# A change to a kernel

A Trainium2 kernel in Tile. Each change is traced through the code before it is run; then its result is given, and at the end why.

## The inputs

The reference program's inputs, by name, type and shape:

~~~text
x: float32 [4, 512, 256]
ctx_2048: float32 [4, 1024, 512]
mask_S_fk1: float32 [512]
mask_S_fk0: float32 [512]
L0_xattn_Wq: float32 [256, 1024]
L0_xattn_Wk: float32 [512, 1024]
L0_xattn_Wv: float32 [512, 1024]
L0_xattn_Wo: float32 [1024, 256]
L0_xattn_bo: float32 [256]
L0_xattn_token_indices_A: int32 [2]
L0_xattn_token_indices_B: int32 [2]
L1_xattn_wq: float32 [256, 256]
L1_xattn_wk: float32 [512, 64]
L1_xattn_wv: float32 [512, 64]
L1_xattn_wo: float32 [256, 256]
L1_xattn_norm_w: float32 [256]
L2_xattn_Wq: float32 [256, 1024]
L2_xattn_Wk: float32 [512, 1024]
L2_xattn_Wv: float32 [512, 1024]
L2_xattn_Wo: float32 [1024, 256]
L2_xattn_bo: float32 [256]
L2_xattn_token_indices_A: int32 [2]
L2_xattn_token_indices_B: int32 [2]
L3_xattn_Wq: float32 [256, 1024]
L3_xattn_Wk: float32 [512, 1024]
L3_xattn_Wv: float32 [512, 1024]
L3_xattn_Wo: float32 [1024, 256]
L3_xattn_bo: float32 [256]
L3_xattn_token_indices_A: int32 [2]
L3_xattn_token_indices_B: int32 [2]
~~~

## The kernel

This version passes the check below.

~~~python
from contextlib import ExitStack
import concourse.bass as bass
import concourse.tile as tile
from concourse import mybir
from concourse.masks import make_identity
from concourse._compat import with_exitstack
FP = mybir.dt.float32
BF = mybir.dt.bfloat16
I32 = mybir.dt.int32
AF = mybir.ActivationFunctionType
ALU = mybir.AluOpType
AX = mybir.AxisListType
PSUM = bass.MemoryType.PSUM
P = 128
B, S, C = 4, 512, 256
T, CT = 1024, 512
NI = S // P
NT = T // P
KC = C // P
KT = CT // P
EPS = 1e-5
SUPPRESS = 20.0
class Group:
    def __init__(self, **kw):
        self.__dict__.update(kw)
        self.masked = self.l != 1
        self.width = 64 if self.masked else 32
        self.base = 0 if self.masked else 64 * self.h
        self.rows = [slice(self.base + j * self.width, self.base + (j + 1) * self.width) for j in range(2)]
        self.name = f"{self.l}_{self.b}_{self.u}"
def units(b):
    out = []
    for l in range(4):
        for u in range(8):
            out.append(
                Group(l=l, b=b, u=u, p=u, r=u // 2, h=u % 2, first=u == 0, last=u == 7)
            )
    return out
def order():
    streams = [units(0) + units(2), units(1) + units(3)]
    at, out, ended, gq_ended = [0, 0], [], {}, -9
    def ready(s):
        if at[s] == len(streams[s]):
            return False
        g, n = streams[s][at[s]], len(out)
        if g.first and g.l > 0 and n < ended[g.l - 1, g.b] + (4 if g.l == 1 else 3):
            return False
        return not (g.first and g.l == 1 and n < gq_ended + 2)
    while any(at[s] < len(streams[s]) for s in range(2)):
        want = sorted(range(2), key=lambda s: at[s] + (8.5 if s else 0))
        s = next((s for s in want if ready(s)), None)
        if s == 1 and at[1] == 0 and at[0] < 8:
            s = None
        if s is None:
            out.append(None)
            continue
        g = streams[s][at[s]]
        if g.last:
            ended[g.l, g.b] = len(out)
            if g.l == 1:
                gq_ended = len(out)
        out.append(g)
        at[s] += 1
    return out
@with_exitstack
def kernel_body(ctx: ExitStack, tc: tile.TileContext, a: dict, out: bass.AP):
    nc = tc.nc
    def pool(name, **kw):
        return ctx.enter_context(tc.tile_pool(name=name, bufs=1, **kw))
    sb = pool("sb")
    ps = pool("ps", space=PSUM)
    def t_(shape, tag, name, bufs=1, dtype=FP):
        return sb.tile(shape, dtype, tag=tag, name=name, bufs=bufs)
    ps_all = ps.tile([P, 4, 1024], FP, tag="ps", name="ps")
    places = [0, 1, 2, 3]
    class Place:
        def __init__(self):
            self.n = places.pop(0)
            self.ap = ps_all[:, self.n, :]
        def back(self):
            places.append(self.n)
    st_all = t_([P, 2, NT + 1, 2 * S], "st", "st")
    def st_slot(n):
        return st_all[:, n // (NT + 1), n % (NT + 1), :]
    ctx.enter_context(tc.manual_schedule())
    ident = t_([P, P], "ident", "ident")
    make_identity(nc, ident)
    ones = t_([P, P], "ones", "ones")
    nc.vector.memset(ones, 1.0)
    eps = t_([P, 1], "eps", "eps")
    nc.vector.memset(eps, EPS)
    sel = t_([P, 4, 32], "sel", "sel")
    nc.vector.tensor_copy(
        sel, ident.rearrange("p (g d) -> p g d", d=32)[:, :, 16:17].to_broadcast([P, 4, 32])
    )
    def one_row(j):
        t = ident[:, j : j + 1]
        return t
    part = t_([P, 5], "part", "part")
    for n in range(3):
        nc.vector.tensor_tensor(part[:, n : n + 1], one_row(n), one_row(3 + n), ALU.add)
        nc.vector.tensor_tensor(part[:, n : n + 1], part[:, n : n + 1], one_row(64 + n), ALU.add)
        nc.vector.tensor_tensor(part[:, n : n + 1], part[:, n : n + 1], one_row(67 + n), ALU.add)
    for n in range(2):
        nc.vector.reduce_sum(part[:, 3 + n : 4 + n], ident[:, 3 * n : 3 * n + 3], axis=AX.X)
        rest = t_([P, 1], "rest", f"rest{n}")
        nc.vector.reduce_sum(rest, ident[:, 64 + 3 * n : 64 + 3 * n + 3], axis=AX.X)
        nc.vector.tensor_tensor(part[:, 3 + n : 4 + n], part[:, 3 + n : 4 + n], rest, ALU.add)
    aug_q = t_([P, S], "aug_q", "aug_q", dtype=BF)
    aug_k = {}
    def load_masks():
        def st_tile(name, shape, _n=[8]):
            _n[0] += 1
            return st_slot(_n[0])[:, 0 : shape[1]]
        m = st_tile("mask", (P, S))
        nc.vector.memset(m, 0.0)
        for j in range(2):
            for n, name in enumerate(("mask_S_fk1", "mask_S_fk0")):
                nc.sync.dma_start(
                    out=m[64 * j + 3 * n : 64 * j + 3 * n + 3, :], in_=a[name].partition_broadcast(3)
                )
        nc.vector.tensor_scalar(m, m, 1.0, SUPPRESS, ALU.subtract, ALU.mult)
        total = st_tile("mask_total", (P, S))
        nc.vector.memset(total, 0.0)
        for n in range(3):
            low = st_tile(f"mask_bf{n}", (P, S)).bitcast(BF)[:, 0:S]
            nc.vector.tensor_copy(low, m)
            wide = st_tile(f"mask_wide{n}", (P, S))
            nc.vector.tensor_copy(wide, low)
            nc.vector.scalar_tensor_tensor(
                total, wide, part[:, n : n + 1], total, ALU.mult, ALU.add
            )
            if n < 2:
                nc.vector.tensor_tensor(m, m, wide, ALU.subtract)
        nc.vector.tensor_copy(aug_q, total)
    def make_keys(l):
        idx_i = t_([P, 4], "idx_i", f"idx_i{l}", dtype=I32)
        for j, n in enumerate("AB"):
            nc.sync.dma_start(
                out=idx_i[:, 2 * j : 2 * j + 2],
                in_=a[f"L{l}_xattn_token_indices_{n}"].partition_broadcast(P),
            )
        idx = t_([P, 4], "idx", f"idx{l}")
        wrap = t_([P, 4], "wrap", f"wrap{l}")
        nc.vector.tensor_copy(idx, idx_i)
        nc.vector.tensor_scalar(wrap, idx, 0.0, float(T), ALU.is_lt, ALU.mult)
        nc.vector.tensor_tensor(idx, idx, wrap, ALU.add)
        key = st_slot(15)
        nc.gpsimd.iota(
            key, pattern=[[1, T]], base=0, channel_multiplier=0, allow_small_or_imprecise_dtypes=True
        )
        at = []
        for j in range(2):
            t = st_slot(16 + j)
            nc.vector.tensor_scalar(t, key, idx[:, 2 * j : 2 * j + 1], None, ALU.is_equal)
            nc.vector.scalar_tensor_tensor(
                t, key, idx[:, 2 * j + 1 : 2 * j + 2], t, ALU.is_equal, ALU.max
            )
            at.append(t)
        nc.vector.scalar_tensor_tensor(at[0], at[1], 0.5, at[0], ALU.is_lt, ALU.mult)
        nc.vector.tensor_scalar(at[0], at[0], part[:, 3:4], None, ALU.mult)
        aug_k[l] = t_([P, T], f"aug_k{l}", f"aug_k{l}", dtype=BF)
        nc.vector.scalar_tensor_tensor(
            aug_k[l], at[1], part[:, 4:5], at[0], ALU.mult, ALU.add
        )
    columns = {}
    def load_column(name):
        t = t_([P, KC], "col" + name, "col" + name)
        nc.sync.dma_start(out=t, in_=a[name].rearrange("(k p) -> p k", p=P))
        columns[name] = t
    xs, ctx_t = {}, {}
    def new_state(l, b):
        xs[l, b] = t_([P, KC, S], "x", f"x_{l}_{b}", bufs=5)
        return xs[l, b]
    def load_parts(b, first):
        at_slot = [-1]
        def raw_tile(name, shape):
            if not first:
                return t_(list(shape), "stage", name)
            at_slot[0] += 1
            return st_slot(at_slot[0]).rearrange("p (i c) -> p i c", i=shape[1])
        def part_x():
            raw = raw_tile(f"xraw{b}", (P, NI, C))
            nc.sync.dma_start(out=raw, in_=a["x"][b].rearrange("(i p) c -> p i c", p=P))
            def rest():
                x = new_state(0, b)
                w = Place()
                m = w.ap
                for kc in range(KC):
                    for i in range(NI):
                        nc.tensor.transpose(
                            m[:, kc * S + i * P : kc * S + (i + 1) * P],
                            raw[:, i, kc * P : (kc + 1) * P], ident,
                        )
                return lambda: (nc.scalar.copy(x, m.rearrange("p (k q) -> p k q", q=S)), w.back())
            return rest
        def part_ctx(n):
            if n == 0:
                ctx_t[b] = t_([P, KT, T], "ctx", f"ctx{b}", bufs=3)
            raw = raw_tile(f"craw_{b}_{n}", (P, 2, CT))
            nc.sync.dma_start(
                out=raw,
                in_=a["ctx_2048"][b, 2 * n * P : 2 * (n + 1) * P, :].rearrange("(t p) c -> p t c", p=P),
            )
            def rest():
                w = Place()
                m = w.ap
                for k in range(KT):
                    for i in range(2):
                        nc.tensor.transpose(
                            m[:, (2 * k + i) * P : (2 * k + i + 1) * P],
                            raw[:, i, k * P : (k + 1) * P], ident,
                        )
                def evacuate():
                    nc.scalar.copy(
                        ctx_t[b][:, :, 2 * n * P : 2 * (n + 1) * P],
                        m.rearrange("p (k q) -> p k q", q=2 * P),
                    )
                    w.back()
                return evacuate
            return rest
        return [lambda n=n: part_ctx(n) for n in range(4)] + [part_x]
    def w_tile(g, n, kk, bufs):
        return t_([P, kk, P], f"w{n}", f"w{n}_{g.name}", bufs=bufs)
    def load_k(g):
        if g.masked or g.first:
            g.wk = load_kv(g, "k")
    def load_kv(g, n):
        w = w_tile(g, n, KT, 2)
        if g.masked:
            nc.sync.dma_start(
                out=w,
                in_=a[f"L{g.l}_xattn_W{n}"][:, g.p * P : (g.p + 1) * P].rearrange("(k p) c -> p k c", p=P),
            )
        else:
            nc.gpsimd.memset(w, 0.0)
            for k in range(KT):
                nc.sync.dma_start(
                    out=w[:, k, :].rearrange("p (g d) -> p g d", d=32)[:, :, 0:16],
                    in_=a[f"L1_xattn_w{n}"][k * P : (k + 1) * P, :].rearrange("p (g d) -> p g d", d=16),
                )
        return w
    def load_qvo(g):
        if g.masked or g.first:
            g.wv = load_kv(g, "v")
        if g.masked:
            cols = slice(g.p * P, (g.p + 1) * P)
            g.wq = w_tile(g, "q", KC, 2)
            nc.sync.dma_start(
                out=g.wq, in_=a[f"L{g.l}_xattn_Wq"][:, cols].rearrange("(k p) c -> p k c", p=P)
            )
            g.wo = t_([P, C], "wo", f"wo_{g.name}", bufs=5)
            nc.sync.dma_start(out=g.wo, in_=a[f"L{g.l}_xattn_Wo"][cols, :])
        elif g.h == 0:
            g.wq = w_tile(g, "q", KC, 2)
            nc.gpsimd.memset(g.wq, 0.0)
            for k in range(KC):
                nc.sync.dma_start(
                    out=g.wq[:, k, :].rearrange("p (g d) -> p g d", d=32)[:, :, 0:16],
                    in_=a["L1_xattn_wq"][k * P : (k + 1) * P, :].rearrange(
                        "p (g r d) -> p g r d", r=4, d=16
                    )[:, :, g.r, :],
                )
        else:
            g.wo = t_([P, C], "wo", f"wo_{g.name}", bufs=5)
            nc.gpsimd.memset(g.wo, 0.0)
            for i in range(4):
                at = 64 * i + 16 * g.r
                nc.sync.dma_start(out=g.wo[32 * i : 32 * i + 16, :], in_=a["L1_xattn_wo"][at : at + 16, :])
    gq = {}
    def k_half(g, n):
        if n == 0:
            g.kt = t_([P, T], "kt" if g.masked else "kt1", f"kt_{g.name}", bufs=2 if g.masked else 1)
        w = Place()
        m = w.ap[:, 0:512]
        for k in range(KT):
            nc.tensor.matmul(
                m, lhsT=g.wk[:, k, :], rhs=ctx_t[g.b][:, k, n * 512 : (n + 1) * 512],
                start=(k == 0), stop=(k == KT - 1),
            )
        return lambda: (nc.scalar.copy(g.kt[:, n * 512 : (n + 1) * 512], m), w.back())
    def v_half(g, n):
        if n == 0:
            g.v = t_([P, NT, P], "v" if g.masked else "v1", f"v_{g.name}", bufs=2 if g.masked else 1)
        w = Place()
        m = w.ap[:, 0:512]
        for t in range(4):
            for k in range(KT):
                nc.tensor.matmul(
                    m[:, t * P : (t + 1) * P],
                    lhsT=ctx_t[g.b][:, k, (4 * n + t) * P : (4 * n + t + 1) * P], rhs=g.wv[:, k, :],
                    start=(k == 0), stop=(k == KT - 1),
                )
        def evacuate():
            nc.scalar.copy(g.v[:, 4 * n : 4 * n + 4, :], m.rearrange("p (t q) -> p t q", q=P))
            w.back()
            if not g.masked:
                v = g.v.rearrange("p t (g d) -> p t g d", d=32)
                nc.vector.memset(v[:, 4 * n : 4 * n + 4, :, 16:17], 1.0)
        return evacuate
    def project_q(g):
        g.qt = t_([P, S], "qt" if g.masked else "qt1", f"qt_{g.name}", bufs=2 if g.masked else 1)
        x = xs[g.l, g.b] if g.masked else gq[g.b, "xn"]
        w = Place()
        m = w.ap[:, 0:S]
        for k in range(KC):
            nc.tensor.matmul(m, lhsT=g.wq[:, k, :], rhs=x[:, k, :], start=(k == 0), stop=(k == KC - 1))
        return lambda: (nc.scalar.mul(g.qt, m, 0.125 if g.masked else 0.25), w.back())
    def reciprocal_rows(out_, in_, room):
        turned = room[:, 0:S]
        short = t_([P, S // 32, 1], "short", f"short{len(turns)}")
        turns.append(0)
        nc.vector.transpose(turned, in_)
        nc.vector.reciprocal(short, turned.rearrange("p (c r) -> p c r", r=32)[:, :, 0:1])
        nc.vector.transpose(
            out_.rearrange("p (c r) -> p c r", r=32), short.to_broadcast([P, S // 32, 32])
        )
    turns = []
    def norm_square(b):
        gq[b, "xn"] = t_([P, KC, S], "xn", f"xn{b}")
        nc.scalar.activation(gq[b, "xn"], xs[1, b], AF.Square)
    def rms_norm(b, room):
        x, xn, nw = xs[1, b], gq[b, "xn"], columns["L1_xattn_norm_w"]
        w = Place()
        m = w.ap[:, 0:S]
        for k in range(KC):
            nc.tensor.matmul(m, lhsT=ones, rhs=xn[:, k, :], start=(k == 0), stop=(k == KC - 1))
        def evacuate():
            inv = t_([P, S], "stage", f"inv{b}")
            nc.scalar.activation(inv, m, AF.Sqrt, bias=eps, scale=1.0 / C)
            w.back()
            reciprocal_rows(inv, inv, room)
            for k in range(KC):
                nc.vector.scalar_tensor_tensor(
                    xn[:, k, :], x[:, k, :], nw[:, k : k + 1], inv, ALU.mult, ALU.mult
                )
        return evacuate
    def scores(g):
        g.st = [st_slot((NT + 1) * g.ring + t) for t in range(NT)]
        g.mx = st_slot((NT + 1) * g.ring + NT)
        for t in range(NT):
            w = Place()
            m = w.ap
            keys = slice(t * P, (t + 1) * P)
            for j in range(2):
                nc.tensor.matmul(
                    m[:, j * S : (j + 1) * S], lhsT=g.kt[g.rows[j], keys], rhs=g.qt[g.rows[j], :],
                    start=True, stop=not g.masked,
                )
            if g.masked:
                for j in range(2):
                    nc.tensor.matmul(
                        m[:, j * S : (j + 1) * S], lhsT=aug_k[g.l][g.rows[j], keys],
                        rhs=aug_q[g.rows[j], :], start=False, stop=True,
                    )
            if not g.masked and t in (2, 5):
                nc.vector.tensor_copy(g.st[t], m)
            else:
                nc.scalar.copy(g.st[t], m)
            w.back()
            if t:
                nc.vector.tensor_tensor(g.mx, g.st[0] if t == 1 else g.mx, g.st[t], ALU.max)
    def attend(g, blocks=range(NT)):
        if blocks[0] == 0:
            g.place = Place()
            g.po, g.psum = g.place.ap[:, 0:S], g.place.ap[:, S : 2 * S]
        for t in blocks:
            for j in range(2):
                nc.tensor.matmul(
                    g.po[g.rows[j], :], lhsT=g.v[:, t, g.rows[j]], rhs=g.st[t][:, j * S : (j + 1) * S],
                    start=(t == 0), stop=(t == NT - 1),
                )
    def keep_out(g):
        half = slice(g.base, g.base + 64)
        if g.h == 0:
            gq[g.b, "o"] = t_([P, S], "o1", f"o1_{g.name}")
        nc.scalar.copy(gq[g.b, "o"][half, :], g.po[half, :])
        if g.h == 0:
            g.place.back()
    def sums(g):
        if g.masked:
            for j in range(2):
                nc.tensor.matmul(
                    g.psum[g.rows[j], :], lhsT=ones[:, 0:64], rhs=g.acc[:, j * S : (j + 1) * S],
                    start=True, stop=True,
                )
        else:
            nc.tensor.matmul(
                g.psum, lhsT=sel.rearrange("p g d -> p (g d)"), rhs=gq[g.b, "o"], start=True, stop=True
            )
    def max_rows(g):
        w = Place()
        m = w.ap
        for n in range(2 * NI):
            nc.tensor.transpose(m[:, n * P : (n + 1) * P], g.mx[:, n * P : (n + 1) * P], ident)
        g.mcol = t_([P, 2 * NI], "mcol", f"mcol_{g.name}", bufs=2)
        nc.vector.tensor_reduce(g.mcol, m.rearrange("p (n k) -> p n k", k=P), AX.X, ALU.max)
        w.back()
    def max_everywhere(g):
        g.mb_place = Place()
        g.mb = g.mb_place.ap
        for n in range(2 * NI):
            nc.tensor.transpose(
                g.mb[:, n * P : (n + 1) * P], g.mcol[:, n : n + 1].to_broadcast([P, P]), ident
            )
    def exponentials(g, t):
        st = g.st[t]
        nc.vector.tensor_tensor(st, st, g.mb, ALU.subtract)
        if t == NT - 1:
            g.mb_place.back()
        nc.scalar.activation(st, st, AF.Exp)
        if not g.masked or t == 0:
            return
        g.acc = g.mx
        if t < g.now:
            running_sum(g, t)
    def running_sum(g, t):
        nc.gpsimd.tensor_tensor(g.acc, g.st[0] if t == 1 else g.acc, g.st[t], ALU.add)
    def rest_of_sum(g, behind):
        if g.now < NT:
            gate = t_([P, 1], "gate", f"gate_{g.name}")
            nc.gpsimd.tensor_copy(gate, behind.mx[:, 0:1])
        for t in range(g.now, NT):
            running_sum(g, t)
    def normalise(g):
        if not g.masked and g.h == 0:
            return
        g.ot = t_([P, S], "ot", f"ot_{g.name}")
        reciprocal_rows(g.ot, g.psum, g.mx)
        nc.vector.tensor_tensor(g.ot, g.po if g.masked else gq[g.b, "o"], g.ot, ALU.mult)
        g.place.back()
    def project_out(g):
        if not g.masked and g.h == 0:
            return
        x, acc = xs[g.l, g.b], xs.get((g.l + 1, g.b))
        opens = acc is None
        if opens:
            acc = new_state(g.l + 1, g.b)
        w = Place()
        m = w.ap
        for k in range(KC):
            nc.tensor.matmul(
                m[:, k * S : (k + 1) * S], lhsT=g.wo[:, k * P : (k + 1) * P], rhs=g.ot,
                start=True, stop=True,
            )
        y = m.rearrange("p (k q) -> p k q", q=S)
        if opens and g.masked:
            bo = columns[f"L{g.l}_xattn_bo"]
            for k in range(KC):
                nc.vector.scalar_tensor_tensor(
                    acc[:, k, :], y[:, k, :], bo[:, k : k + 1], x[:, k, :], ALU.add, ALU.add
                )
        else:
            nc.vector.tensor_tensor(acc, y, x if opens else acc, ALU.add)
        w.back()
    def store(b):
        x = xs[4, b]
        o = t_([P, NI, C], "stage", f"out{b}")
        w = Place()
        m = w.ap
        for i in range(NI):
            for k in range(KC):
                nc.tensor.transpose(
                    m[:, i * C + k * P : i * C + (k + 1) * P], x[:, k, i * P : (i + 1) * P], ident
                )
        nc.scalar.copy(o, m.rearrange("p (i c) -> p i c", c=C))
        w.back()
        nc.sync.dma_start(out=out[b].rearrange("(i p) c -> p i c", p=P), in_=o)
    groups = order()
    place = {(g.l, g.b, g.u): n for n, g in enumerate(groups) if g is not None}
    def at(n):
        return groups[n] if 0 <= n < len(groups) else None
    def share(g):
        if not g.masked and not g.first:
            head = groups[place[1, g.b, 0]]
            g.kt, g.v = head.kt, head.v
            if g.h == 1:
                g.qt = groups[place[1, g.b, g.u - 1]].qt
    parts = {}
    for b in range(B):
        first = place[0, b, 0]
        for n, part_of in enumerate(load_parts(b, first == 0)):
            parts.setdefault(-3 if first == 0 else first - 7 + n, []).append(part_of)
    for n in range(-3, len(groups) + 3):
        g, g1, g2 = at(n), at(n - 1), at(n - 2)
        soon, next_ = at(n + 2), at(n + 1)
        rests = [p() for p in parts.get(n, ())]
        if n == -3:
            load_k(at(0))
            load_qvo(at(0))
            load_k(at(1))
            load_masks()
            make_keys(0)
        if n == 0:
            for l in (0, 2, 3):
                load_column(f"L{l}_xattn_bo")
            load_column("L1_xattn_norm_w")
        if n > -2 and at(n + 3):
            load_k(at(n + 3))
        if soon and n > -2:
            load_qvo(soon)
        kk, vv, qq, norm, last = [], [], [], [], []
        if soon and (soon.masked or soon.first):
            kk = [(3.4, lambda h=h: k_half(soon, h)) for h in range(2)]
        if next_ and (next_.masked or next_.first):
            vv = [(3.6, lambda h=h: v_half(next_, h)) for h in range(2)]
        if next_ and (next_.masked or next_.h == 0):
            qq = [(1.7, lambda: project_q(next_))]
        if next_ and not next_.masked and next_.first:
            norm = [(1.7, lambda: rms_norm(next_.b, st_slot((NT + 1) * ((n - 1) % 2) + NT)))]
        raw = [(1.0, rest) for rest in rests]
        has_y = g2 and (g2.masked or g2.h == 1)
        late_sum = g1 and g1.masked and g1.now < NT
        cover, behind, after = [], [], []
        if g1 and g1.masked:
            if late_sum and not has_y:
                cover = [(5.2, lambda: attend(g1, range(0, 6)))]
                behind = [(1.7, lambda: attend(g1, range(6, NT)))]
            else:
                cover = [(6.9, lambda: attend(g1))]
            (vv if late_sum and len(vv) == 2 else behind).insert(
                1 if late_sum and len(vv) == 2 else 0, (0.9, lambda: sums(g1))
            )
        elif g1:
            if g:
                cover = (kk or vv)[:1]
                kk, vv = (kk[1:], vv) if kk else (kk, vv[1:])
            after = [(6.9, lambda: (attend(g1), lambda: keep_out(g1))[1])]
            if g1.h == 1:
                last = [(0.4, lambda: sums(g1))]
        if has_y:
            behind.append((1.7, lambda: project_out(g2)))
        if norm:
            after = norm + after + kk + vv + raw + last + qq
        else:
            after = qq + after + kk + raw + vv + last
        def run(items):
            for _, w in items:
                done = w()
                if callable(done):
                    done()
        if g:
            g.ring = n % 2
            g.now = 5 if next_ and not next_.masked else NT
            share(g)
            scores(g)
            if g1 and g1.masked:
                rest_of_sum(g1, g)
        run(cover)
        if g:
            max_rows(g)
        run(behind)
        if g:
            max_everywhere(g)
        events = [(0.4 + 1.13 * t, lambda t=t: exponentials(g, t)) for t in range(NT)] if g else []
        now = 0.0
        for us, w in after:
            done = w()
            now += us
            if callable(done):
                while events and events[0][0] < now:
                    events.pop(0)[1]()
                done()
        for _, e in events:
            e()
        if g1:
            normalise(g1)
        if n == 0:
            make_keys(2)
            make_keys(3)
        if soon and not soon.masked and soon.first:
            norm_square(soon.b)
        if g2 and g2.l == 3 and g2.last:
            store(g2.b)
def kernel(**inputs):
    import numpy as _np
    import concourse.bacc as _bacc
    import concourse.tile as _tile
    from concourse import mybir as _mybir
    from concourse.bass_utils import run_bass_kernel_spmd as _run
    nc = _bacc.Bacc("TRN2", target_bir_lowering=False, num_devices=1)
    arrays, args = {}, {}
    for name, value in inputs.items():
        v = _np.ascontiguousarray(value)
        arrays[f"in_{name}_dram"] = v
        args[name] = nc.dram_tensor(
            f"in_{name}_dram", v.shape, _mybir.dt.from_np(v.dtype), kind="ExternalInput"
        ).ap()
    out = nc.dram_tensor("out_0_dram", (B, S, C), _mybir.dt.float32, kind="ExternalOutput").ap()
    with _tile.TileContext(nc) as tc:
        kernel_body(tc, args, out)
    r = _run(nc, [arrays], core_ids=[0])
    return r.results[0]["out_0_dram"]
~~~

## The check

Each version is built for the chip and then run in the instruction-level simulator with its race detector on. The run must end, and the outputs must be finite and agree with the reference within bounds. A version can fail by a data race, a semaphore race, a deadlock, NaN or inf, wrong values, a read of memory that it has not written, or a refusal by the build. The simulator fills memory that was never written with NaN and refuses most reads of bytes that still belong to an earlier tile. Tile gives a tile its slot at its first write; tiles of one tag take their slots in the order in which the code first writes them, while other ready work may be reordered; a deadlock over slots is found when the kernel is built. The race detector takes semaphore waits and drains, with what follows from them, as order. Queue order serves between TensorE's matmuls and transposes, except in the row-tile case below; on another engine it does not order a compute instruction's write after an earlier compute instruction's read, whatever the distance. It also counts as data races, when nothing orders them, two engines on one PSUM bank and 32-partition quadrant, reads included; two matmuls from different row tiles of one tiling mode into one bank and quadrant; and two Pool instructions in which different Q7 cores both read or both write the same 16 partitions, the cores being counted from each operand's start partition. A wait on an engine's compute instruction covers its earlier compute instructions. Most reads of SBUF or PSUM bytes last written under another tensor's name are refused, padding included.

## Change 1, to the kernel above

~~~diff
--- before.py
+++ after.py
@@ -36,32 +36,13 @@
                 Group(l=l, b=b, u=u, p=u, r=u // 2, h=u % 2, first=u == 0, last=u == 7)
             )
     return out
+TURNS = (
+    "0000000011010101010101001101010101010100110000000000000011111100"
+    "1101010101010101011011111001010101001100010100111111110011111111"
+)
 def order():
     streams = [units(0) + units(2), units(1) + units(3)]
-    at, out, ended, gq_ended = [0, 0], [], {}, -9
-    def ready(s):
-        if at[s] == len(streams[s]):
-            return False
-        g, n = streams[s][at[s]], len(out)
-        if g.first and g.l > 0 and n < ended[g.l - 1, g.b] + (4 if g.l == 1 else 3):
-            return False
-        return not (g.first and g.l == 1 and n < gq_ended + 2)
-    while any(at[s] < len(streams[s]) for s in range(2)):
-        want = sorted(range(2), key=lambda s: at[s] + (8.5 if s else 0))
-        s = next((s for s in want if ready(s)), None)
-        if s == 1 and at[1] == 0 and at[0] < 8:
-            s = None
-        if s is None:
-            out.append(None)
-            continue
-        g = streams[s][at[s]]
-        if g.last:
-            ended[g.l, g.b] = len(out)
-            if g.l == 1:
-                gq_ended = len(out)
-        out.append(g)
-        at[s] += 1
-    return out
+    return [streams[int(s)].pop(0) for s in TURNS]
 @with_exitstack
 def kernel_body(ctx: ExitStack, tc: tile.TileContext, a: dict, out: bass.AP):
     nc = tc.nc
@@ -108,6 +89,74 @@
         nc.vector.tensor_tensor(part[:, 3 + n : 4 + n], part[:, 3 + n : 4 + n], rest, ALU.add)
     aug_q = t_([P, S], "aug_q", "aug_q", dtype=BF)
     aug_k = {}
+    MASKED = (0, 2, 3)
+    NX = 4 * len(MASKED)
+    FAR = 4.0 * T
+    rank = t_([P, NX], "rank", "rank")
+    key_rows = {}
+    def order_keys():
+        tok_i = t_([P, NX], "tok_i", "tok_i", dtype=I32)
+        for i, l in enumerate(MASKED):
+            for j, n in enumerate("AB"):
+                at = 4 * i + 2 * j
+                nc.sync.dma_start(
+                    out=tok_i[:, at : at + 2],
+                    in_=a[f"L{l}_xattn_token_indices_{n}"].partition_broadcast(P),
+                )
+        def room(n, k=NX):
+            return st_slot(17)[:, n * 256 : n * 256 + k]
+        def square(n):
+            return room(n, NX * NX).rearrange("p (j i) -> p j i", i=NX)
+        def of_j(t):
+            return t.rearrange("p (j o) -> p j o", o=1).to_broadcast([P, NX, NX])
+        def of_i(t):
+            return t.rearrange("p (o i) -> p o i", o=1).to_broadcast([P, NX, NX])
+        tok, valid, first, far = (t_([P, NX], n, n) for n in ("tok", "valid", "first", "far"))
+        pos, key = t_([P, NT], "pos", "pos"), t_([P, NT], "key", "key")
+        col, some = t_([P, 1], "col", "col"), t_([P, 4], "some", "some")
+        before = square(0)
+        nc.gpsimd.iota(
+            before, pattern=[[1, NX], [-1, NX]], base=0, channel_multiplier=0,
+            allow_small_or_imprecise_dtypes=True,
+        )
+        nc.gpsimd.iota(
+            pos, pattern=[[P, NT]], base=0, channel_multiplier=1, allow_small_or_imprecise_dtypes=True
+        )
+        nc.vector.tensor_copy(tok, tok_i)
+        nc.vector.tensor_scalar(far, tok, 0.0, float(T), ALU.is_lt, ALU.mult)
+        nc.vector.tensor_tensor(tok, tok, far, ALU.add)
+        nc.vector.tensor_scalar(valid, tok, 0.0, None, ALU.is_ge)
+        nc.vector.scalar_tensor_tensor(valid, tok, float(T), valid, ALU.is_lt, ALU.mult)
+        same = square(1)
+        nc.vector.tensor_tensor(same, of_j(tok), of_i(tok), ALU.is_equal)
+        nc.vector.scalar_tensor_tensor(same, before, 0.5, same, ALU.is_gt, ALU.mult)
+        nc.vector.tensor_reduce(first, same, AX.X, ALU.max)
+        nc.vector.scalar_tensor_tensor(first, first, 0.5, valid, ALU.is_lt, ALU.mult)
+        nc.vector.tensor_tensor(same, of_j(tok), of_i(tok), ALU.is_gt)
+        nc.vector.tensor_tensor(same, same, of_i(first), ALU.mult)
+        nc.vector.reduce_sum(rank, same, axis=AX.X)
+        nc.vector.reduce_sum(some[:, 0:1], first, axis=AX.X)
+        nc.vector.tensor_tensor(far, tok, rank, ALU.subtract)
+        nc.vector.scalar_tensor_tensor(far, far, -FAR, first, ALU.add, ALU.mult)
+        nc.vector.tensor_scalar(far, far, FAR, None, ALU.add)
+        nc.vector.tensor_copy(col, pos[:, 0:1])
+        nc.vector.tensor_scalar(pos, pos, some[:, 0:1], None, ALU.subtract)
+        nc.vector.tensor_copy(key, pos)
+        for j in range(NX):
+            nc.vector.scalar_tensor_tensor(key, pos, far[:, j : j + 1], key, ALU.is_ge, ALU.add)
+        nc.vector.tensor_scalar(far, rank, col, None, ALU.is_equal)
+        nc.vector.tensor_tensor(far, far, first, ALU.mult)
+        nc.vector.tensor_tensor(far, far, tok, ALU.mult)
+        nc.vector.reduce_sum(some[:, 1:2], far, axis=AX.X)
+        nc.vector.tensor_scalar(some[:, 2:3], pos[:, 0:1], 0.0, None, ALU.is_ge)
+        nc.vector.scalar_tensor_tensor(
+            key[:, 0:1], key[:, 0:1], some[:, 2:3], some[:, 1:2], ALU.mult, ALU.add
+        )
+        for b in range(B):
+            key_rows[b] = t_([P, NT], f"key_rows{b}", f"key_rows{b}", dtype=I32)
+            nc.vector.tensor_scalar(key_rows[b], key, float(T * b), None, ALU.add)
+        nc.vector.scalar_tensor_tensor(rank, rank, 1.0, valid, ALU.add, ALU.mult)
+        nc.vector.tensor_scalar(rank, rank, 1.0, None, ALU.subtract)
     def load_masks():
         def st_tile(name, shape, _n=[8]):
             _n[0] += 1
@@ -133,36 +182,25 @@
             if n < 2:
                 nc.vector.tensor_tensor(m, m, wide, ALU.subtract)
         nc.vector.tensor_copy(aug_q, total)
-    def make_keys(l):
-        idx_i = t_([P, 4], "idx_i", f"idx_i{l}", dtype=I32)
-        for j, n in enumerate("AB"):
-            nc.sync.dma_start(
-                out=idx_i[:, 2 * j : 2 * j + 2],
-                in_=a[f"L{l}_xattn_token_indices_{n}"].partition_broadcast(P),
-            )
-        idx = t_([P, 4], "idx", f"idx{l}")
-        wrap = t_([P, 4], "wrap", f"wrap{l}")
-        nc.vector.tensor_copy(idx, idx_i)
-        nc.vector.tensor_scalar(wrap, idx, 0.0, float(T), ALU.is_lt, ALU.mult)
-        nc.vector.tensor_tensor(idx, idx, wrap, ALU.add)
-        key = st_slot(15)
+    def make_keys():
+        key = st_slot(15)[:, 0:P]
         nc.gpsimd.iota(
-            key, pattern=[[1, T]], base=0, channel_multiplier=0, allow_small_or_imprecise_dtypes=True
+            key, pattern=[[1, P]], base=0, channel_multiplier=0, allow_small_or_imprecise_dtypes=True
         )
-        at = []
-        for j in range(2):
-            t = st_slot(16 + j)
-            nc.vector.tensor_scalar(t, key, idx[:, 2 * j : 2 * j + 1], None, ALU.is_equal)
+        for i, l in enumerate(MASKED):
+            at = []
+            for j in range(2):
+                t = st_slot(15 + i // 2)[:, (1 + 2 * (i % 2) + j) * P : (2 + 2 * (i % 2) + j) * P]
+                one, two = (rank[:, 4 * i + 2 * j + n : 4 * i + 2 * j + n + 1] for n in range(2))
+                nc.vector.tensor_scalar(t, key, one, None, ALU.is_equal)
+                nc.vector.scalar_tensor_tensor(t, key, two, t, ALU.is_equal, ALU.max)
+                at.append(t)
+            nc.vector.scalar_tensor_tensor(at[0], at[1], 0.5, at[0], ALU.is_lt, ALU.mult)
+            nc.vector.tensor_scalar(at[0], at[0], part[:, 3:4], None, ALU.mult)
+            aug_k[l] = t_([P, P], f"aug_k{l}", f"aug_k{l}", dtype=BF)
             nc.vector.scalar_tensor_tensor(
-                t, key, idx[:, 2 * j + 1 : 2 * j + 2], t, ALU.is_equal, ALU.max
-            )
-            at.append(t)
-        nc.vector.scalar_tensor_tensor(at[0], at[1], 0.5, at[0], ALU.is_lt, ALU.mult)
-        nc.vector.tensor_scalar(at[0], at[0], part[:, 3:4], None, ALU.mult)
-        aug_k[l] = t_([P, T], f"aug_k{l}", f"aug_k{l}", dtype=BF)
-        nc.vector.scalar_tensor_tensor(
-            aug_k[l], at[1], part[:, 4:5], at[0], ALU.mult, ALU.add
-        )
+                aug_k[l], at[1], part[:, 4:5], at[0], ALU.mult, ALU.add
+            )
     columns = {}
     def load_column(name):
         t = t_([P, KC], "col" + name, "col" + name)
@@ -198,10 +236,14 @@
             if n == 0:
                 ctx_t[b] = t_([P, KT, T], "ctx", f"ctx{b}", bufs=3)
             raw = raw_tile(f"craw_{b}_{n}", (P, 2, CT))
-            nc.sync.dma_start(
-                out=raw,
-                in_=a["ctx_2048"][b, 2 * n * P : 2 * (n + 1) * P, :].rearrange("(t p) c -> p t c", p=P),
-            )
+            for i in range(2):
+                nc.gpsimd.indirect_dma_start(
+                    out=raw[:, i, :], out_offset=None,
+                    in_=a["ctx_2048"].rearrange("b t c -> (b t) c"),
+                    in_offset=bass.IndirectOffsetOnAxis(
+                        ap=key_rows[b][:, 2 * n + i : 2 * n + i + 1], axis=0
+                    ),
+                )
             def rest():
                 w = Place()
                 m = w.ap
@@ -345,15 +387,15 @@
             for j in range(2):
                 nc.tensor.matmul(
                     m[:, j * S : (j + 1) * S], lhsT=g.kt[g.rows[j], keys], rhs=g.qt[g.rows[j], :],
-                    start=True, stop=not g.masked,
-                )
-            if g.masked:
+                    start=True, stop=not g.masked or t > 0,
+                )
+            if g.masked and t == 0:
                 for j in range(2):
                     nc.tensor.matmul(
                         m[:, j * S : (j + 1) * S], lhsT=aug_k[g.l][g.rows[j], keys],
                         rhs=aug_q[g.rows[j], :], start=False, stop=True,
                     )
-            if not g.masked and t in (2, 5):
+            if t in ((3,) if g.masked else (2, 5)):
                 nc.vector.tensor_copy(g.st[t], m)
             else:
                 nc.scalar.copy(g.st[t], m)
@@ -484,13 +526,19 @@
     for n in range(-3, len(groups) + 3):
         g, g1, g2 = at(n), at(n - 1), at(n - 2)
         soon, next_ = at(n + 2), at(n + 1)
-        rests = [p() for p in parts.get(n, ())]
+        rests = []
+        def start_parts():
+            rests.extend(p() for p in parts.get(n, ()))
+        if n > -3:
+            start_parts()
         if n == -3:
+            order_keys()
+            start_parts()
             load_k(at(0))
             load_qvo(at(0))
             load_k(at(1))
             load_masks()
-            make_keys(0)
+            make_keys()
         if n == 0:
             for l in (0, 2, 3):
                 load_column(f"L{l}_xattn_bo")
@@ -531,7 +579,7 @@
         if has_y:
             behind.append((1.7, lambda: project_out(g2)))
         if norm:
-            after = norm + after + kk + vv + raw + last + qq
+            after = after + kk + vv[:-1] + norm + raw + vv[-1:] + last + qq
         else:
             after = qq + after + kk + raw + vv + last
         def run(items):
@@ -550,6 +598,8 @@
         if g:
             max_rows(g)
         run(behind)
+        if norm:
+            norm_square(next_.b)
         if g:
             max_everywhere(g)
         events = [(0.4 + 1.13 * t, lambda t=t: exponentials(g, t)) for t in range(NT)] if g else []
@@ -565,11 +615,6 @@
             e()
         if g1:
             normalise(g1)
-        if n == 0:
-            make_keys(2)
-            make_keys(3)
-        if soon and not soon.masked and soon.first:
-            norm_square(soon.b)
         if g2 and g2.l == 3 and g2.last:
             store(g2.b)
 def kernel(**inputs):
~~~

### Trace

1. Hunks, in order.
 - `order()` is replaced by a fixed 128-character `TURNS`, which alters the whole interleaving of the two streams.
 - `order_keys()` is new: small tiles `tok_i`, `tok`, `valid`, `first`, `far`, `pos`, `key`, `col`, `some`, `rank`, `key_rows{b}`, plus scratch in `st_slot(17)`.
 - `make_keys()` builds three `aug_k` tiles of width P, with its scratch in slots 15 and 16.
 - `part_ctx` gathers context rows by `indirect_dma_start` on gpsimd.
 - `scores` applies the mask only at `t == 0`, and the vector copy is taken at t=3 for masked groups.
 - The loop at n=-3 orders keys before the parts start.
 - The `norm` order changes, and `norm_square(next_.b)` moves to after `run(behind)` one turn before the first unit.
 - Tags `kt1`, `v1`, `qt1`, `xn` and `o1` keep one buffer each.

2. Length and balance of `TURNS`. In eights, the ones in line 1 are 0,5,3,5,3,2,0,6 = 24, and in line 2 they are 5,4,6,4,3,4,6,8 = 40. That gives 64 ones and 64 zeros, and each stream has 64 groups, so `pop(0)` never runs dry.

3. Positions of the levels.
 - Stream 0: l0 b0 at 0..7. l1 b0 at 10,12,14,16,18,20,22,23. l2 b0 at 26..39. l3 b0 at 42..49. l0 b2 at 50..55,62,63. l1 b2 at 66..80. l2 b2 at 83..99. l3 b2 at 102..119.
 - Stream 1: l0 b1 at 8,9,11,13,15,17,19,21. l1 b1 at 24,25,27,29,31,33,35,37. l2 b1 at 40,41,56..61. l3 b1 at 64..77. l0 b3 at 79..88. l1 b3 at 91..107. l2 b3 at 110..117. l3 b3 at 120..127.

4. Is each state complete before the next level reads it? `project_out(g2)` runs at last+2 in `behind`, and `project_q(next_)` runs at first-1 in `after`. This needs first >= last+3. The gaps are 7→10, 23→26, 39→42, 63→66, 80→83, 99→102, 21→24, 37→40, 61→64, 88→91, 107→110 and 117→120, all exactly 3. For level 1, the removed rule asked for 4 because `norm_square` ran at first-2. It now runs at first-1 after `run(behind)`, so 3 is enough. This closes.

5. The removed `order()` also held `not (g.first and g.l == 1 and n < gq_ended + 2)`. Does `TURNS` keep that between batches? l1 b0 ends at 23 and l1 b1 begins at 24. The old rule would have asked for 25 or later. l1 b1 → l1 b2 (37→66) and b2 → b3 (80→91) are fine. What hangs on this rule must be followed for 23→24.

6. `kt1` at n=22. `soon = at(24)` is l1 b1 u0 with `first` true, so `kk = [... k_half(soon, h) ...]`. `k_half` with n==0 makes `g.kt = t_([P, T], ... "kt1", ... bufs=1)` and its evacuation `nc.scalar.copy(g.kt[:, ...], m)` is the first write. This is traced at n=22, in `cover` or `after`.
 At n=23, `g` is l1 b0 u7. `share(g)` sets `g.kt = head.kt`, the b0 tile, and `scores(g)` reads `g.kt[g.rows[j], keys]` for all eight t. So the b0 tile of the single-slot tag has reads traced after the b1 tile's first write. The b1 copy waits for the slot, and the slot is freed only after the reads at n=23.

7. Could those reads run ahead and free the slot? The matmuls of `k_half` have filled a `Place`, and the copy that empties it is the one waiting for `kt1`. `w.back()` puts that place back in the Python list at trace time, while its next matmul writer still depends on the blocked copy.
 There are four places. At the start of n=23 all are in the list: the group at 21 was masked and its place came back in `normalise(g1)` at n=22, and the group at 22 has not attended yet. `scores` takes eight turns through a list of four, so it reuses the place held by `k_half`. That matmul waits for the copy, the copy waits for the slot, and the slot waits for the last scores of n=23. The cycle does not rest on the queue order of ScalarE. `tc.manual_schedule()` keeps ScalarE's instructions in the written order, which closes a second cycle, since the evacuations of `scores` stand behind the blocked copy.

8. `v1`, the same boundary. At n=23, `next_` is at(24), so `v_half(next_, h)` writes the b1 `v1` tile. `attend` of the group at 23 runs at n=24 and reads the b0 `v1` through `g.v[:, t, g.rows[j]]`. This is again a first write before the last read of a one-slot tag, so a second cycle of the same kind.

9. The other single tags there. `qt1` for b1 is written in `qq` at n=23, after `scores(23)`. `o1` for b1 is written by `keep_out` at n=25, after the `sums` and `normalise` of b0 at n=24. `xn` for b1 is written at n=23, while its last b0 reader, `project_q` of u6, ran at n=21. These close.

10. `order_keys` arithmetic. `before[j,i] = j - i`, so `first` marks a valid token with no earlier equal one. `rank` counts smaller distinct tokens. `far = tok - rank` for first ones and `FAR` otherwise. A row pos>=0 gets pos plus the count of `far <= pos`, which is the pos-th unselected token. A row with pos<0 is zeroed by `some[:, 2:3]` and gets the token whose rank equals `col`. At most 12 tokens are selected, all inside block t=0, which justifies masking only at `t == 0`. `rank` ends at -1 for invalid tokens, which matches no key. `key_rows` adds T*b, at most 4095. The permutation is consistent.

11. Scratch and first writes. `st_slot(17)` holds two 144-element squares at 0 and 256. Raw loads use slots 0..4 and the masks 9..16. `make_keys` comes after the masks and writes the parts of slots 15 and 16 that it reads. `some[:, 0:3]` columns are each written before their reads. Nothing unwritten is read.

12. The gather. `raw[:, i, :]` is [P, 512] and the index is a [P,1] int32 column on gpsimd, which the Trainium skill's "DMA: Bandwidth & Descriptors" page names as the engine for indirect DMA. The destination rows are distinct partitions. GpSimd work in `order_keys` is two iotas to SBUF with no PSUM operand. `start=False` matmuls at t=0 follow their own `start=True` in separate banks for j=0 and j=1. `aug_k` shrinks by more than the small tiles add, so space closes.

13. Weighing. The arithmetic, the scratch and the level gaps hold. The fault is the lost spacing between l1 b0 (last at 23) and l1 b1 (first at 24): the one-slot `kt1` is first written for b1 at n=22 while b0's tile is still read by `scores` at n=23, and `v1` repeats it a turn later. The cycle runs through the four PSUM places, so no schedule avoids it. The expected outcome is a slot deadlock, most likely reported at build.

Verdict before the run: it deadlocks (chance of passing: 4 in 100).

### Result

The version deadlocked.

~~~text
DeadlockException: Deadlock detected!
Tile wq_1_1_2_3921 (needed by I-3922, InstMemset from kernel.py::298) is waiting for a slot of tag 'wq' of pool 'sb' (bufs=2); all of that tag's slots are held by wq_1_1_0_3554, wq_2_0_0_3815.
Tile kt_1_1_0_3633 (needed by I-3644, InstTensorCopy from kernel.py::323) is waiting for a slot of tag 'kt1' of pool 'sb' (bufs=1); all of that tag's slots are held by kt_1_0_0_1781.
If the tiles on a line above must be live at the same time, raise bufs= for their tag or give some of them another tag.
  line 635, in kernel: with _tile.TileContext(nc) as tc:
~~~

## Trying a fix

Steps 6 and 8 found it: the message's `kt_1_1_0` waits for the one `kt1` slot, held by `kt_1_0_0`. The `wq` line is downstream: `wq_1_1_0` awaits `project_q` at n=23. A repair must supply one slot beyond `kt1` and `v1` together.

~~~diff
--- before.py
+++ after.py
@@ -313,5 +313,5 @@
     def k_half(g, n):
         if n == 0:
-            g.kt = t_([P, T], "kt" if g.masked else "kt1", f"kt_{g.name}", bufs=2 if g.masked else 1)
+            g.kt = t_([P, T], "kt" if g.masked else "kv1", f"kt_{g.name}", bufs=2 if g.masked else 3)
         w = Place()
         m = w.ap[:, 0:512]
@@ -324,5 +324,5 @@
     def v_half(g, n):
         if n == 0:
-            g.v = t_([P, NT, P], "v" if g.masked else "v1", f"v_{g.name}", bufs=2 if g.masked else 1)
+            g.v = t_([P, NT, P], "v" if g.masked else "kv1", f"v_{g.name}", bufs=2 if g.masked else 3)
         w = Place()
         m = w.ap[:, 0:512]
~~~

Both tiles take 4096 bytes per partition. With three shared slots, b1's keys take the free one at n=22. Its values take b0's key slot at n=23, since `cover` runs after `scores(23)`; b0's values stay until n=24. The extra 4096 bytes fit within the 5376 that the smaller `aug_k` frees, the new small tiles included. Both tiles are wholly written before reading. A wrong value or race that the deadlock hid is the remaining risk. Chance of passing: 85 in 100.

The patched version passed the check.

The run confirms that a third slot shared by keys and values removes the deadlock; it did not test the `v1` clash alone, and the patched version was not run on a chip. The patch cures the fault for the check, keeps `TURNS` and gives up 4096 bytes per partition; sharing the slots makes b1's values wait for the last reads of b0's keys. "must supply one slot" is too strong: spacing the two batches far enough apart in `TURNS` would also end the conflict.

## Why change 1 failed

The deciding rule is the check's own: a tile gets its slot at its first write, and tiles of one tag are first written in code order. A one-buffer tag therefore allows no first write traced ahead of the old tile's last read when those reads depend on that write. Before the change, `n < gq_ended + 2` in `order()` forbade a level-1 batch to start in the turn right after the last unit of another.

On a chip. The build stops while the instructions are being ordered, so no program exists and nothing reaches a chip.

The trace in hindsight. Steps 5 to 8 decided it, and the counts 24 and 40 and the twelve gaps of 3 recount correctly. Step 7's aside that ScalarE's written order "closes a second cycle" assumes that the evacuations of `scores` are queued behind the blocked copy, which the message does not show; the cycle through `Place` stands without it. The message does not name step 8's `v1`, but the code bears the clash out. The pass of the patched version settles the doubts about key order, scratch, gather and space in steps 10 to 12 for the checker.

To carry over. When a computed issue order is replaced by a fixed table, take each constraint of the removed scheduler, find what it protects in the changed code, and test the table against that. For every tag, compare the place in the code order of a tile's first write with that of the last read of the tile whose slot it needs, prefetch distance and the order within a turn included. A write traced ahead of that read deadlocks when the read depends on it.
